# A change to a kernel

A Trainium2 kernel in raw Bass. Each change is traced through the code before it is run; then its result is given, and at the end why.

## The inputs

From the reference program:

~~~python
kernel_name = 'mk_early_fusion_d2_tok_img256_r4_4976a1'
~~~

The reference program's inputs, by name, type and shape:

~~~text
x: float32 [4, 64, 128, 64]
txt: float32 [4, 77, 64]
L0_tok_W: float32 [64, 1152]
L0_attn_pre_g: float32 [64]
L0_attn_pre_b: float32 [64]
L0_attn_post_g: float32 [64]
L0_attn_post_b: float32 [64]
L0_attn_norm_w: float32 [2, 64]
L0_attn_inproj_w: float32 [2, 512, 64]
L0_attn_conv_w: float32 [2, 256, 1, 4]
L0_attn_conv_b: float32 [2, 256]
L0_attn_xproj_w: float32 [2, 48, 256]
L0_attn_dtproj_w: float32 [2, 256, 16]
L0_attn_dtproj_b: float32 [2, 256]
L0_attn_A_log: float32 [2, 256, 16]
L0_attn_D_param: float32 [2, 256]
L0_attn_outproj_w: float32 [2, 64, 256]
L0_attn_normf_w: float32 [64]
L0_ffn_gamma: float32 [64]
L0_ffn_beta: float32 [64]
L0_ffn_Wr: float32 [64, 8]
L0_ffn_br: float32 [8]
L0_ffn_W1: float32 [8, 64, 128]
L0_ffn_b1: float32 [8, 128]
L0_ffn_W2: float32 [8, 128, 64]
L0_ffn_b2: float32 [8, 64]
L1_attn_A: float32 [64]
L1_attn_Bv: float32 [64]
L1_attn_C: float32 [64, 48]
L1_attn_M: float32 [48, 8, 1]
L1_attn_M_phi_plus: float32 [24, 64, 64]
L1_attn_M_phi_minus: float32 [24, 64, 64]
L1_ffn_router_w1: float32 [64, 32]
L1_ffn_router_b1: float32 [32]
L1_ffn_router_w2: float32 [32, 6]
L1_ffn_router_b2: float32 [6]
L1_ffn_expert_w1: float32 [6, 64, 64]
L1_ffn_expert_b1: float32 [6, 64]
L1_ffn_expert_w2: float32 [6, 64, 64]
L1_ffn_expert_b2: float32 [6, 64]
L1_ffn_expert_w3: float32 [6, 64, 64]
L1_ffn_expert_b3: float32 [6, 64]
~~~

## The kernel

This version passes the check below. Parts that the changes do not touch are left out, as marked.

~~~python
import concourse.bass as bass
import concourse.mybir as mybir
import numpy as np
from contextlib import ExitStack
BATCH, CH, TIME, VARS = 4, 64, 128, 64
TXT = 77
PATCH, STRIDE = 16, 8
NPATCH = (TIME + STRIDE - PATCH) // STRIDE + 1
FREQ = PATCH // 2 + 1
F = 64
TOK = VARS * NPATCH + TXT
CHK = 3
TC = TOK // CHK
PAIRCOLS = 2 * TOK
TILES = -(-PAIRCOLS // 128)
PADCOLS = TILES * 128
EPS = 1e-5
D, NS, R, KC = 256, 16, 16, 4
LAYERS = 2
SLOTS = BATCH * CHK
SW = TC + 4
E0, HID0 = 8, 128
SS, KF, KX = 64, 24, 8
CL = 8
NCH = -(-TOK // CL)
AW = CL - 1 + NCH * CL + 1
E1N, RH = 6, 32
XW = (TIME + STRIDE) // 2 * VARS
UW = 2 * TC
BIG = 1e30
SERIES_BELOW = 1.0 / 64
PD = 12
SKIP_AT = 7
POOL_GATE_AT = 5
PE_PIECE_AT, ACT_PIECE_AT, DVE_PIECE_AT = (1, 3, 5), (2, 4, 6, 9, 12), (7, 15, 20, 26, 28, 29)
V_PREG, V_PREB, V_POSTG, V_POSTB, V_NFW, V_G0, V_B0, V_RB1, V_A, V_BV = range(10)
M_CB, M_DTB, M_D, M_NW, M_A = 0, 2, 4, 6, 7
MCOLS = M_A + 2 * NS
W_U, W_G, W_X, W_DT, W_O, W_C = 0, 512, 768, 1024, 1280, 1664
W_SIZE = W_C + MCOLS + 1
V_EPS, V_EPS2 = 10, 11
V_SIZE = 12
C_SIZE = 416 + V_SIZE
E0_SIZE, E1_SIZE, ATT_SIZE = 2728, 3365, 320
def fusion_program(nc, t):
    fp32, bf16 = mybir.dt.float32, mybir.dt.bfloat16
    ALU, ACT, AX = mybir.AluOpType, mybir.ActivationFunctionType, mybir.AxisListType
    ds = bass.ds
    ctx = ExitStack()
    with ctx:
        def sb(name, shape, dt=fp32):
            return ctx.enter_context(nc.sbuf_tensor(name, shape, dt))
        def sem(name):
            return ctx.enter_context(nc.semaphore(name))
        H = sb("H", [128, PAIRCOLS])
        Z = sb("Z", [128, PADCOLS])
        big1 = sb("big1", [128, (2 * SLOTS + 1) * UW])
        X = big1[:, 0:BATCH * XW].rearrange("p (b m) -> p b m", b=BATCH)
        U = big1[:, 0:(SLOTS + 1) * UW]
        SG = big1[:, (SLOTS + 1) * UW:]
        QI = big1[:, 0:CL * 2048].rearrange("p (i d e) -> p i d e", i=CL, d=F // 2)
        big2 = sb("big2", [128, NCH * 128])
        HB = big2[:, 0:2 * NS * TC].rearrange("p (j t) -> p j t", j=2 * NS)
        cut = [2 * NS * TC]
        def scan_buffer(n):
            cut[0] += n
            return big2[:, cut[0] - n:cut[0]]
# ... lines 68 to 71 left out
        bcs = [scan_buffer(184).bitcast(bf16)[:, 0:TC] for _ in range(2)]
        dt_ = [scan_buffer(UW) for _ in range(2)]
        dtu = [scan_buffer(UW), sb("dtu1", [128, UW])[:, :]]
        SH = big2[:, :].rearrange("p (c b d) -> p c b d", c=NCH, b=BATCH)
        hn2 = sb("hn2", [128, max(SLOTS * SW, BATCH * AW)])
        LG = hn2[:, 0:AW * BATCH].rearrange("p (q b w) -> p q b w", q=2, b=2)
        nb = sb("nb", [128, 9 * TC])
# ... lines 79 to 88 left out
        ident, center, mean = (cst[:, 128 * i:128 * i + 128] for i in range(3))
# ... lines 90 to 95 left out
        psum = ctx.enter_context(nc.psum_tensor("psum", [128, 4096], fp32))
# ... lines 97 to 116 left out
        mphi = big1[0:48, 14254:18350]
        wv = mw[0][:, 0:1024].rearrange("p (c s) -> p c s", c=16)
        attc = mw[0][:, 1024:1024 + ATT_SIZE]
        cs, ct, m2 = attc[0:64, 0:48], attc[0:48, 48:112], attc[0:48, 112:120]
        cmask, acol, bcol = attc[:, 120:136], attc[:, 136:137], attc[:, 137:138]
        pw, ab, abr = attc[:, 138:147], attc[:, 147:155], attc[:, 155:163]
        abrep = attc[0:64, 163:291]
        gk = attc[0:48, 291:307].rearrange("p (q j) -> p q j", q=2)
        gfull = attc[0:48, 307:315]
        kf, km, kx = (mw[1][:, 256 * i:256 * i + 256].rearrange("p (m e) -> p m e", m=4)
                      for i in range(3))
        xt = nb[:, 0:2304].rearrange("p (k b q d) -> p k b q d", k=9, b=2, q=2)
        def wu(l):
            return mw[l][:, W_U:W_U + 512].rearrange("p (k d) -> p k d", k=2)
        def wx(l):
            return mw[l][:, W_X:W_X + 256].rearrange("p (k m) -> p k m", k=2)
        def wo(l, half, par):
            at = W_O + 192 * half + 64 * (1 - par)
            return mw[l][:, at:at + 128]
        def bank(i, n=TC):
            return psum[:, 512 * i:512 * i + n]
        def col(l, i):
            return mw[l][:, W_C + i:W_C + i + 1]
# ... lines 140 to 159 left out
        h1_ready, gelu_done, wrep, hs_done, e_out, h_e0 = (sem(n) for n in (
            "h1_ready", "gelu_done", "wrep", "hs_done", "e_out", "h_e0"))
        l1_ready, a1_done, l2_ready, a2_done, wrep1, hs1_done, e1_out, h_e1 = (sem(n) for n in (
            "l1_ready", "a1_done", "l2_ready", "a2_done", "wrep1", "hs1_done", "e1_out", "h_e1"))
        rh_mm, rh_done, lg_zero, lg_ready = (sem(n) for n in (
            "rh_mm", "rh_done", "lg_zero", "lg_ready"))
        g_mm, g_ready, kj_mm, kj_ready, q_mm, q_ready, p_mm, wv_ready = (sem(n) for n in (
            "g_mm", "g_ready", "kj_mm", "kj_ready", "q_mm", "q_ready", "p_mm", "wv_ready"))
        a_step, xt_mm, xt_ready, v_mm, st_step, f_out, h_att = (sem(n) for n in (
            "a_step", "xt_mm", "xt_ready", "v_mm", "st_step", "f_out", "h_att"))
        sel2_ready = sem("sel2_ready")
        T_SMALL = 1500
        centered, squared, var_ready = sem("centered"), sem("squared"), sem("var_ready")
# ... lines 173 to 181 left out
        CR_SCAN, CR_DBU, CR_HC, CR_YACC, CR_CC, CR_YOUT = 4, 4, 4, 4, 2, 3
        SETUP = 16 * 6
        t["r_soft"], t["r_top"] = 20 + 3, (14, 20 + 19)
        @block.sync
        def _(sp):
            for dst, src in ((cst[:, :], t["cst"]), (big2[0:18, 0:4096 + PATCH], t["w18"]),
                             (big2[:, 5120:7168], t["inp"]), (mw[0][:, :], t["mw0"]),
                             (mw[1][:, :], t["mw1"])):
                sp.dma_start(dst, src).then_inc(setup_loaded, 16)
            sp.dma_start(H[:, :].rearrange("p (b t) -> p b t", b=2)[:, :, VARS * NPATCH:],
                         t["txt"].rearrange("p (b t) -> p b t", b=2)).then_inc(setup_loaded, 16)
            for b in range(BATCH):
                sp.dma_start(X[:, b, :], t["x"][:, b * XW:(b + 1) * XW]).then_inc(xload[b], 16)
            sp.wait_ge(z_updated, 15)
            sp.dma_start(e0, t["e0"]).then_inc(e0_loaded, 16)
            sp.dma_start(mphi, t["mphi"]).then_inc(att_loaded, 16)
            sp.dma_start(attc[:, 0:138], t["att"]).then_inc(att_loaded, 16)
            sp.wait_ge(f_out, 1)
            sp.dma_start(big1[:, 0:E1_SIZE], t["e1"]).then_inc(e1_loaded, 16)
            sp.wait_ge(h_e1, 8)
            sp.dma_start(t["out"], H[:, :]).then_inc(stored, 16)
            sp.wait_ge(stored, 16)
        def scan_pool(pool, l):
            with pool.Fori(0, 2) as bp:
                for si in range(6):
                    s = 6 * bp + si
                    S = 12 * l + s
                    for j in range(2 * NS):
                        n = j // 2
                        if j % 2 == 0:
                            pool.wait_ge(ccopied, 193 * l + 16 * s + n + 1 + CR_CC)
                        pool.wait_ge(y_acc, 32 * S + j - 3 + CR_YACC)
                        pool.wait_ge(scanned, 32 * S + 2 * l + j + 1 + CR_SCAN)
                        nc.gpsimd.tensor_tensor(prod[j % 4], HB[:, j, :], csb[n % 2],
                                                ALU.mult).then_inc(hc_done, 1)
                        if j == POOL_GATE_AT:
                            pool.wait_ge(y_out, 2 * S + CR_YOUT)
                            g = big1[:, ds((SLOTS + s) * UW, UW)]
                            nc.gpsimd.tensor_tensor(g, g, y1, ALU.mult).then_inc(gated, 1)
            pool.wait_ge(y_out, 24 * (l + 1) + CR_YOUT)
            g = SG[:, 11 * UW:12 * UW]
            nc.gpsimd.tensor_tensor(g, g, y1, ALU.mult).then_inc(gated, 1)
        @block.gpsimd
        def _(pool):
            nc.gpsimd.memset(hn2[:, :], 0.0).then_inc(zeroed, 1)
            nc.gpsimd.memset(Z[:, PAIRCOLS:], 0.0).then_inc(zeroed, 1)
            for l in range(LAYERS):
                scan_pool(pool, l)
            pool.wait_ge(z_updated, 15)
            nc.gpsimd.memset(wtok, 0.0).then_inc(wtok_zero, 1)
            nc.gpsimd.memset(hn2[:, 0:BATCH * AW], 0.0).then_inc(lg_zero, 1)
            pool.wait_ge(h_att, 16)
            nc.gpsimd.memset(wtok, 0.0).then_inc(wtok_zero, 1)
        def norm_pe(pe, cn, rn, cmat, src, extra, emat):
            with pe.Fori(0, 2) as bp:
                for c in range(3):
                    pe.wait_ge(normed, 6 * cn + 3 * bp + c + 1)
                    nc.tensor.matmul(bank(c), cmat, src[:, ds(bp * TOK + c * TC, TC)],
                                     start=True, stop=True).then_inc(centered, 1)
                for c in range(3):
                    pe.wait_ge(squared, 6 * rn + 3 * bp + c + 1)
                    last = nc.tensor.matmul(bank(3 + c), mean, sq[c], start=True,
                                            stop=extra is None)
                    if extra is not None:
                        pe.wait_ge(zsq, 3 * bp + c + 1)
                        last = nc.tensor.matmul(bank(3 + c), emat, extra[c], start=False, stop=True)
                    last.then_inc(var_ready, 1)
# ... lines 249 to 287 left out
        def rep_b(pe, l, s, n, q):
            S = 12 * l + s
            pe.wait_ge(dbu_done, 32 * S + 2 * n - 2 + CR_DBU)
            if n == 0 or n == NS:
                pe.wait_ge(pre_dve, PD * (13 * l + s + (n // NS)) + 4)
            q = (q + n // NS) % 2
            nc.tensor.matmul(bank(2 + n % 2), sel[:, n % NS:n % NS + 1].broadcast_to([128, 128]),
                             bcs[q], start=True, stop=True).then_inc(brep, 1)
        def rep_c(pe, l, s, n, q):
            pe.wait_ge(ccopied, 193 * l + 16 * s + n + CR_CC)
            q = (q + n // NS) % 2
            m = NS + n % NS
            nc.tensor.matmul(bank(4), sel[:, m:m + 1].broadcast_to([128, 128]),
                             bcs[q], start=True, stop=True).then_inc(crep, 1)
        def scan_pe(pe, l):
# ... lines 303 to 308 left out
            with pe.Fori(0, 2) as bp:
                for si in range(6):
                    s, q = 6 * bp + si, si % 2
                    S = 12 * l + s
# ... lines 313 to 341 left out
        def spread_pe(pe, use):
            pe.wait_ge(wtok_ready, use + 1)
            for g in range(TILES):
                last = nc.tensor.matmul(psum[:, 512 + 128 * g:640 + 128 * g], wtok[:, g, :], ident,
                                        start=True, stop=True, skip_group_check=True)
            last.then_inc(wt_mm, 1)
        def experts0_pe(pe):
            pe.wait_ge(wt_split, 4)
            with pe.Fori(0, 3) as kk:
                for r in range(2):
# ... lines 352 to 356 left out
                    def down(u):
                        pe.wait_ge(hs_done, 16 * k + u + 1 + 4)
                        par = u % 2
                        nc.tensor.matmul(psum[64 * par:64 * par + 64,
                                              512 * (4 + r):512 * (4 + r) + TC],
                                         w2s[:, u // 2, :], hsc[u % 4], start=False, stop=u >= 14,
                                         skip_group_check=True).then_inc(e_out, 1)
                    for u in range(16):
                        e, par = u // 2, u % 2
# ... lines 366 to 385 left out
                    def second(e):
                        pe.wait_ge(a1_done, 6 * k + e + 1 + 2)
                        pe.wait_ge(a2_done, 6 * k + e - 1 + 2)
                        nc.tensor.matmul(bank(2 + e % 2), w123[:, 1, e, :], hid[e % 2], start=True,
                                         stop=True).then_inc(l2_ready, 1)
                        pe.wait_ge(hs1_done, 6 * k + e - 1 + 2)
                        nc.tensor.matmul(bank(4 + e % 2), sel2[:, e, :], wtb[:, cols], start=True,
                                         stop=True).then_inc(wrep1, 1)
                    def third(e):
                        pe.wait_ge(hs1_done, 6 * k + e + 1 + 2)
                        nc.tensor.matmul(bank(6 + r), w123[:, 2, e, :], hsc[2 + e % 2], start=False,
                                         stop=e == E1N - 1).then_inc(e1_out, 1)
# ... lines 398 to 405 left out
                            third(e - 2)
        def filter_pe(pe):
            pe.wait_ge(att_loaded, 32)
            pe.wait_ge(a_step, 17)
            pe.wait_ge(normed, 27)
            nc.tensor.matmul(psum[0:48, 0:8], cs, ab[0:64], start=True, stop=True).then_inc(g_mm, 1)
            nc.tensor.matmul(psum[:, 512:576], abrep, ident[0:64, 0:64], start=True,
                             stop=True).then_inc(p_mm, 1)
            for dp in range(2):
                for g in range(4):
                    mv = mphi.rearrange("o (d q e) -> o d q e", q=2, e=F)
                    last = nc.tensor.matmul(psum[64 * dp:64 * dp + 64,
                                                 512 * (2 + g):512 * (3 + g)],
                                            ct, mv[:, 8 * g:8 * g + 8, dp, :], start=True,
                                            stop=True)
            last.then_inc(q_mm, 1)
            pe.wait_ge(g_ready, 1)
            mv = mphi.rearrange("o (d e) -> o e d", e=F)
            for q in range(2):
                for e in range(F):
                    last = nc.tensor.matmul(psum[64 * q:64 * q + 64, 3584 + 8 * e:3592 + 8 * e],
                                            mv[:, e, :], gk[:, q, :], start=True, stop=True,
                                            skip_group_check=True)
            last.then_inc(kj_mm, 1)
            pe.wait_ge(wv_ready, 1)
            for k in range(9):
                if k >= 2:
                    pe.wait_ge(xt_ready, k - 1)
                for bp in range(2):
                    at = bp * TOK + 128 * k
                    last = nc.tensor.matmul(psum[:, 512 * (k % 2) + 128 * bp:
                                                 512 * (k % 2) + 128 * bp + 128],
                                            Z[:, at:at + 128], ident, start=True, stop=True,
                                            skip_group_check=True)
                last.then_inc(xt_mm, 1)
            pe.wait_ge(xt_ready, 9)
            pe.wait_ge(q_ready, 8)
            pe.wait_ge(kj_ready, 3)
            for k in range(9):
                if k >= 2:
                    pe.wait_ge(st_step, 16 * (k - 1) + 1)
                for c in range(min(16, NCH - 1 - 16 * k)):
                    for dp in range(2):
                        col_at = 2048 * (k % 2) + 128 * c
                        last = nc.tensor.matmul(
                            psum[64 * dp:64 * dp + 64, col_at:col_at + 128], wv[:, c, :],
                            xt[:, k, :, :, :].rearrange("p b q (d z) -> p (b q) d z", z=2)[
                                :, :, :, dp], start=True, stop=True, skip_group_check=True)
                last.then_inc(v_mm, 1)
            pe.wait_ge(st_step, NCH)
            pe.wait_ge(lg_ready, 24)
            for m in range(KX // 2):
                for i in range(CL):
                    wk = (kf if 2 * m < i else kx if 2 * m == i else km)[:, m, :]
                    for q in range(2):
                        base = CL - 1 + i - 2 * m
                        nc.tensor.matmul(
                            psum[64 * q:64 * q + 64, 512 * i:512 * i + 2 * NCH], wk,
                            LG[:, q, :, base:base + CL * (NCH - 1) + 1:CL], start=(m == 0),
                            stop=False, skip_group_check=True)
            for d in range(F // 2):
                for i in range(CL):
                    for q in range(2):
                        last = nc.tensor.matmul(
                            psum[64 * q:64 * q + 64, 512 * i:512 * i + 2 * NCH], QI[:, i, d, :],
                            SH[:, :, q:q + 3:2, d].rearrange("p c b -> p b c"), start=False,
                            stop=(d == F // 2 - 1), skip_group_check=True)
            last.then_inc(f_out, 1)
        @block.tensor
        def _(pe):
            pe.wait_ge(setup_loaded, SETUP)
# ... lines 477 to 515 left out
            experts0_pe(pe)
            pe.wait_ge(h_e0, 8)
            norm_pe(pe, 3, 5, center, H, None, None)
            filter_pe(pe)
            pe.wait_ge(h_att, 16)
            norm_pe(pe, 4, 6, center, H, None, None)
            pe.wait_ge(normed, 33)
            pe.wait_ge(e1_loaded, 16)
# ... lines 524 to 536 left out
            experts1_pe(pe)
        def root_act(act, g, c, scale, bias):
            act.wait_ge(var_ready, g + c + 1)
            nc.scalar.activation(lnv[c], bank(3 + c), ACT.Ln, bias=col_eps(bias),
                                 scale=scale).then_inc(ln_done, 1)
            act.wait_ge(ln_done, g + c + 1)
            nc.scalar.activation(rstd[c], lnv[c], ACT.Exp, scale=-0.5).then_inc(rstd_ready, 1)
        def col_eps(v):
            return vec[:, V_EPS:V_EPS + 1] if v == EPS else vec[:, V_EPS2:V_EPS2 + 1]
        def norm_act(act, cn, rn, scale, bias):
            with act.Fori(0, 2) as bp:
                for c in range(3):
                    act.wait_ge(centered, 6 * cn + 3 * bp + c + 1)
                    nc.scalar.activation(sq[c], bank(c), ACT.Square).then_inc(squared, 1)
                for c in range(3):
                    root_act(act, 6 * rn + 3 * bp, c, scale, bias)
# ... lines 553 to 590 left out
        def decay(act, l, s, j, q):
            S = 12 * l + s
            n, half = j // 2, j % 2
            act.wait_ge(scanned, 32 * S + 2 * l + j - 1 + CR_SCAN)
            nc.scalar.activation(bank(5 + j % 2), dt_[q][:, half * TC:(half + 1) * TC], ACT.Exp,
                                 scale=col(l, M_A + half * NS + n)).then_inc(da_ready, 1)
        def copy_c(act, l, s, n):
            act.wait_ge(crep, 193 * l + 16 * s + n + 1)
            act.wait_ge(hc_done, 32 * (12 * l + s) + 2 * n - 2 + CR_HC)
            nc.scalar.activation(csb[n % 2], bank(4), ACT.Identity).then_inc(ccopied, 1)
        def scan_act(act, l):
            for piece in range(5):
# ... lines 603 to 608 left out
            with act.Fori(0, 2) as bp:
                for si in range(6):
                    s, q = 6 * bp + si, si % 2
                    S = 12 * l + s
# ... lines 613 to 624 left out
                    for half in range(2):
                        act.wait_ge(y_acc, 32 * S + 31 + half + CR_YACC)
                        act.wait_ge(gated, 13 * l + s + 2)
                        nc.scalar.activation(y1[:, half * TC:(half + 1) * TC], bank(half),
                                             ACT.Identity).then_inc(y_out, 1)
                        decay(act, l, s + 1, 2 + half, 1 - q)
        def top2_act(act, use):
            act.wait_ge(r_step, t["r_top"][use])
            d = rt[:, T_SMALL + 36 * 4:T_SMALL + 36 * 5]
            nc.scalar.activation(d, d, ACT.Exp).then_inc(r_exp, 1)
        def spread_act(act, use):
            act.wait_ge(wt_mm, use + 1)
            nc.scalar.activation(wtf, psum[:, 512:512 + PADCOLS], ACT.Identity).then_inc(
                wt_copied, 1)
            nc.scalar.activation(wtb, psum[:, 512:512 + PADCOLS], ACT.Identity).then_inc(wt_cast, 1)
        def filter_act(act):
            act.wait_ge(a_step, 17)
            act.wait_ge(q_mm, 1)
            act.wait_ge(kj_mm, 1)
            for i in range(CL):
                nc.scalar.activation(QI[:, i, :, :], psum[:, 1024:3072].rearrange(
                    "p (d e) -> p d e", e=F), ACT.Identity,
                    scale=pw[:, i + 1:i + 2]).then_inc(q_ready, 1)
            for k in range(9):
                act.wait_ge(xt_mm, k + 1)
                nc.scalar.activation(xt[:, k, :, :, :], psum[:, 512 * (k % 2):512 * (k % 2) + 256]
                                     .rearrange("p (b q d) -> p b q d", b=2, q=2),
                                     ACT.Identity).then_inc(xt_ready, 1)
        @block.scalar
        def _(act):
            act.wait_ge(setup_loaded, SETUP)
            for l in range(LAYERS):
                a_cols = mw[l][:, W_C + M_A:W_C + MCOLS]
                nc.scalar.activation(a_cols, a_cols, ACT.Exp).then_inc(a_exp, 1)
            for bp in range(2):
                act.wait_ge(embedded, bp + 1)
                for nh in range(2):
                    dst = H[:, bp * TOK:bp * TOK + VARS * NPATCH].rearrange(
                        "p (v n) -> p n v", v=VARS)[:, 8 * nh:8 * nh + 8, :]
                    last = nc.scalar.activation(
                        dst, psum[:, 512 * (1 + 2 * bp + nh):512 * (2 + 2 * bp + nh)].rearrange(
                            "p (n v) -> p n v", v=VARS), ACT.Identity)
                last.then_inc(h_ready, 1)
            nc.scalar.preload_act_table_set("natural_log_exp_and_others")
            norm_act(act, 0, 0, 1.0 + EPS, EPS * EPS)
            for l in range(LAYERS):
                rms_act(act, l)
                scan_act(act, l)
            norm_act(act, 1, 3, 1.0, EPS * EPS)
            norm_act(act, 2, 4, 1.0 + EPS, EPS * EPS)
            top2_act(act, 0)
            spread_act(act, 0)
            with act.Fori(0, 3) as kk:
                for r in range(2):
                    k = 2 * kk + r
                    for u in range(16):
                        act.wait_ge(h1_ready, 16 * k + u + 1)
                        act.wait_ge(hs_done, 16 * k + u - 3 + 4)
                        nc.scalar.activation(hid[u % 4], bank(u % 2), ACT.Gelu,
                                             bias=b1c[:, u // 2:u // 2 + 1]).then_inc(gelu_done, 1)
            nc.scalar.preload_act_table_set("natural_log_exp_and_others")
            norm_act(act, 3, 5, 1.0, EPS)
            filter_act(act)
            norm_act(act, 4, 6, 1.0, EPS)
            for k in range(5):
                n = min(512, PADCOLS - 512 * k)
                act.wait_ge(rh_mm, k + 1)
                nc.scalar.activation(rhid[:, 512 * k:512 * k + n], bank(k, n), ACT.Relu,
                                     bias=rb1).then_inc(rh_done, 1)
            act.wait_ge(r_step, t["r_soft"])
            nc.scalar.activation(rt[:, 0:36 * E1N], rt[:, 0:36 * E1N], ACT.Exp).then_inc(r_exp, 1)
            top2_act(act, 1)
            spread_act(act, 1)
            with act.Fori(0, 3) as kk:
                for r in range(2):
                    k = 2 * kk + r
                    for e in range(E1N + 1):
                        if e < E1N:
                            act.wait_ge(l1_ready, 6 * k + e + 1)
                            act.wait_ge(l2_ready, 6 * k + e - 1 + 2)
                            nc.scalar.activation(hid[e % 2], bank(e % 2), ACT.Relu,
                                                 bias=eb12[:, e:e + 1]).then_inc(a1_done, 1)
                        if e >= 1:
                            f = e - 1
                            act.wait_ge(l2_ready, 6 * k + f + 1 + 2)
                            act.wait_ge(hs1_done, 6 * k + f - 1 + 2)
                            nc.scalar.activation(hid[2 + f % 2], bank(2 + f % 2), ACT.Relu,
                                                 bias=eb12[:, 6 + f:7 + f]).then_inc(a2_done, 1)
# ... lines 713 to 826 left out
        def drive(dve, l, s, j, q):
            S = 12 * l + s
            n, half = j // 2, j % 2
            dve.wait_ge(brep, 194 * l + 16 * s + n + 1)
            dve.wait_ge(scanned, 32 * S + 2 * l + j - 3 + CR_SCAN)
            if j == 0:
                dve.wait_ge(pre_dve, PD * (13 * l + s) + 12)
            nc.vector.tensor_tensor(dbu[j % 4],
                                    dtu[q][:, half * TC:(half + 1) * TC], bank(2 + n % 2),
                                    ALU.mult).then_inc(dbu_done, 1)
        def scan_dve(dve, l):
# ... lines 838 to 843 left out
            with dve.Fori(0, 2) as bp:
                for si in range(6):
                    s, q, first = 6 * bp + si, si % 2, si % 3 == 0
                    S = 12 * l + s
# ... lines 848 to 863 left out
        def out_dve(dve, l):
            with dve.Fori(0, 2) as bp:
                for c in range(3):
                    dve.wait_ge(outp_ready, 6 * l + 3 * bp + c + 1)
                    z = Z[:, ds(bp * TOK + c * TC, TC)]
                    nc.vector.tensor_tensor(z, z, bank(c), ALU.add).then_inc(z_updated, 1)
        r_count = [0]
        def route_dve(dve, use, n, br, idx):
            G = 2 * TILES
            def then(ins):
                r_count[0] += 1
                ins.then_inc(r_step, 1)
                dve.wait_ge(r_step, r_count[0])
            def wide(i):
                return rt[:, 288 * i:288 * i + G * n].rearrange("p (g e) -> p g e", e=n)
            def small(i):
                return rt[:, T_SMALL + 36 * i:T_SMALL + 36 * i + 36]
            def spread(v):
                return v.unsqueeze(2).broadcast_to([128, G, n])
# ... lines 883 to 894 left out
            def first(src, m, oh):
                then(nc.vector.tensor_reduce(small(m), src, AX.X, ALU.max))
                then(nc.vector.tensor_tensor(eq, src, spread(small(m)), ALU.is_equal))
                then(nc.vector.tensor_tensor(eq, eq, row(idx), ALU.mult))
                then(nc.vector.tensor_reduce(small(3), eq, AX.X, ALU.max))
                then(nc.vector.tensor_tensor(oh, eq, spread(small(3)), ALU.is_equal))
# ... lines 901 to 927 left out
        def filter_dve_weights(dve):
            n = [0]
            def then(ins):
                n[0] += 1
                ins.then_inc(a_step, 1)
                dve.wait_ge(a_step, n[0])
            dve.wait_ge(att_loaded, 32)
            nc.vector.memset(pw[:, 0:1], 1.0)
# ... lines 936 to 943 left out
            then(nc.vector.tensor_copy(abrep.rearrange("p (c i) -> p c i", c=16),
                                       abr[0:64].unsqueeze(1).broadcast_to([64, 16, 8])))
            then(nc.vector.memset(gfull, 0.0))
        def filter_dve(dve):
            dve.wait_ge(g_mm, 1)
            nc.vector.tensor_tensor(gfull, psum[0:48, 0:8], m2, ALU.add).then_inc(a_step, 1)
            dve.wait_ge(a_step, 18)
            for q in range(2):
                nc.vector.tensor_copy(gk[:, q, 0:4], gfull[:, q:q + 7:2])
                last = nc.vector.tensor_copy(gk[:, q, 4:8], m2[:, q:q + 7:2])
            last.then_inc(g_ready, 1)
            dve.wait_ge(p_mm, 1)
            nc.vector.tensor_tensor(
                wv, psum[:, 512:576].unsqueeze(1).broadcast_to([128, 16, 64]),
                cmask.unsqueeze(2).broadcast_to([128, 16, 64]), ALU.mult).then_inc(wv_ready, 1)
            dve.wait_ge(kj_mm, 1)
            kp = psum[:, 3584:4096].rearrange("p (e f m) -> p f m e", e=F, f=2)
            nc.vector.tensor_copy(kf, kp[:, 0, :, :]).then_inc(kj_ready, 1)
            nc.vector.tensor_copy(km, kp[:, 1, :, :]).then_inc(kj_ready, 1)
            nc.vector.tensor_copy(kx[0:64], kp[0:64, 0, :, :])
            nc.vector.tensor_copy(kx[64:128], kp[64:128, 1, :, :]).then_inc(kj_ready, 1)
            nc.vector.memset(SH[:, 0, :, :], 0.0).then_inc(st_step, 1)
            for c in range(NCH - 1):
                if c % 16 == 0:
                    dve.wait_ge(v_mm, c // 16 + 1)
                dve.wait_ge(st_step, c + 1)
                at = 2048 * (c // 16 % 2) + 128 * (c % 16)
                nc.vector.scalar_tensor_tensor(
                    SH[:, c + 1, :, :].rearrange("p b d -> p (b d)"),
                    SH[:, c, :, :].rearrange("p b d -> p (b d)"), pw[:, 8:9],
                    psum[:, at:at + 128], ALU.mult, ALU.add).then_inc(st_step, 1)
            dve.wait_ge(f_out, 1)
            for i in range(CL):
                n = NCH if i < TOK - CL * (NCH - 1) else NCH - 1
                for bp in range(2):
                    at = bp * TOK + i
                    h = H[:, at:at + CL * (n - 1) + 1:CL]
                    nc.vector.tensor_tensor(h, h, psum[:, 512 * i + NCH * bp:
                                                       512 * i + NCH * bp + n],
                                            ALU.add).then_inc(h_att, 1)
        @block.vector
        def _(dve):
            steps = [0]
            def then(ins):
                steps[0] += 1
                ins.then_inc(dve_step, 1)
                dve.wait_ge(dve_step, steps[0])
# ... lines 991 to 1001 left out
            dve.wait_ge(patch_w_ready, 1)
            nc.vector.tensor_copy(gt, psum[:, 0:512].rearrange("p (f j) -> p j f", j=8)).then_inc(
                patch_w_copied, 1)
            then(nc.vector.tensor_copy(sel[:, :], selc))
# ... lines 1006 to 1160 left out
def kernel(**inputs):
# ... lines 1162 to 1166 left out
    t = {k: nc.dram_tensor("in_" + k, v.shape, _mybir.dt.float32, kind="ExternalInput").ap()
         for k, v in arrays.items()}
    t["out"] = nc.dram_tensor("out_h", (128, PAIRCOLS), _mybir.dt.float32,
# ... lines 1170 to 1175 left out
~~~

## The check

Each version is built for the chip and then run in the instruction-level simulator with its race detector on. The run must end, and the outputs must be finite and agree with the reference within bounds. A version can fail by a data race, a semaphore race, a deadlock, NaN or inf, wrong values, a read of memory that it has not written, or a refusal by the build. The simulator fills memory that was never written with NaN and refuses most reads of bytes that still belong to an earlier tile.

## Change 1, to the kernel above

~~~diff
--- before.py
+++ after.py
@@ -32,7 +32,7 @@
 PD = 12
 SKIP_AT = 7
 POOL_GATE_AT = 5
-PE_PIECE_AT, ACT_PIECE_AT, DVE_PIECE_AT = (1, 3, 5), (2, 4, 6, 9, 12), (7, 15, 20, 26, 28, 29)
+PE_PIECE_AT, ACT_PIECE_AT, DVE_PIECE_AT = (1, 3, 5), (2, 4, 6, 8, 11), (7, 14, 18, 24, 26, 28)
 V_PREG, V_PREB, V_POSTG, V_POSTB, V_NFW, V_G0, V_B0, V_RB1, V_A, V_BV = range(10)
 M_CB, M_DTB, M_D, M_NW, M_A = 0, 2, 4, 6, 7
 MCOLS = M_A + 2 * NS
@@ -41,7 +41,7 @@
 V_EPS, V_EPS2 = 10, 11
 V_SIZE = 12
 C_SIZE = 416 + V_SIZE
-E0_SIZE, E1_SIZE, ATT_SIZE = 2728, 3365, 320
+E0_SIZE, E1_SIZE, ATT_SIZE = 2728, 3365, 400
 def fusion_program(nc, t):
     fp32, bf16 = mybir.dt.float32, mybir.dt.bfloat16
     ALU, ACT, AX = mybir.AluOpType, mybir.ActivationFunctionType, mybir.AxisListType
@@ -58,7 +58,8 @@
         X = big1[:, 0:BATCH * XW].rearrange("p (b m) -> p b m", b=BATCH)
         U = big1[:, 0:(SLOTS + 1) * UW]
         SG = big1[:, (SLOTS + 1) * UW:]
-        QI = big1[:, 0:CL * 2048].rearrange("p (i d e) -> p i d e", i=CL, d=F // 2)
+        QB = big1[:, 0:2 * F * SS].rearrange("p (s q e) -> p s q e", s=SS, q=2)
+        ZS = big1[:, 2 * F * SS:(2 * F + NCH) * SS].rearrange("p (c s) -> p c s", s=SS)
         big2 = sb("big2", [128, NCH * 128])
         HB = big2[:, 0:2 * NS * TC].rearrange("p (j t) -> p j t", j=2 * NS)
         cut = [2 * NS * TC]
@@ -72,7 +73,8 @@
         bcs = [scan_buffer(184).bitcast(bf16)[:, 0:TC] for _ in range(2)]
         dt_ = [scan_buffer(UW) for _ in range(2)]
         dtu = [scan_buffer(UW), sb("dtu1", [128, UW])[:, :]]
-        SH = big2[:, :].rearrange("p (c b d) -> p c b d", c=NCH, b=BATCH)
+        SH = big2[:, :].rearrange("p (b s c) -> p b s c", b=2, s=SS)
+        ZT = big2[:, :].rearrange("p (b g m) -> p b g m", b=2, m=128)
         hn2 = sb("hn2", [128, max(SLOTS * SW, BATCH * AW)])
         LG = hn2[:, 0:AW * BATCH].rearrange("p (q b w) -> p q b w", q=2, b=2)
         nb = sb("nb", [128, 9 * TC])
@@ -123,6 +125,7 @@
         abrep = attc[0:64, 163:291]
         gk = attc[0:48, 291:307].rearrange("p (q j) -> p q j", q=2)
         gfull = attc[0:48, 307:315]
+        a8row, apair = attc[:, 315:379], attc[:, 379:395]
         kf, km, kx = (mw[1][:, 256 * i:256 * i + 256].rearrange("p (m e) -> p m e", m=4)
                       for i in range(3))
         xt = nb[:, 0:2304].rearrange("p (k b q d) -> p k b q d", k=9, b=2, q=2)
@@ -163,10 +166,13 @@
             "l1_ready", "a1_done", "l2_ready", "a2_done", "wrep1", "hs1_done", "e1_out", "h_e1"))
         rh_mm, rh_done, lg_zero, lg_ready = (sem(n) for n in (
             "rh_mm", "rh_done", "lg_zero", "lg_ready"))
-        g_mm, g_ready, kj_mm, kj_ready, q_mm, q_ready, p_mm, wv_ready = (sem(n) for n in (
-            "g_mm", "g_ready", "kj_mm", "kj_ready", "q_mm", "q_ready", "p_mm", "wv_ready"))
-        a_step, xt_mm, xt_ready, v_mm, st_step, f_out, h_att = (sem(n) for n in (
-            "a_step", "xt_mm", "xt_ready", "v_mm", "st_step", "f_out", "h_att"))
+        g_mm, g_ready, kj_mm, kj_ready, p_mm, wv_ready = (sem(n) for n in (
+            "g_mm", "g_ready", "kj_mm", "kj_ready", "p_mm", "wv_ready"))
+        qb_zero, q_mm, q_even, q_odd = (sem(n) for n in ("qb_zero", "q_mm", "q_even", "q_odd"))
+        a_step, xt_mm, xt_ready, v_mm, v_copied, state_done, taps_mm, z_mm, z_copied = (
+            sem(n) for n in ("a_step", "xt_mm", "xt_ready", "v_mm", "v_copied", "state_done",
+                             "taps_mm", "z_mm", "z_copied"))
+        zt_mm, zt_copied, f_out, h_att = (sem(n) for n in ("zt_mm", "zt_copied", "f_out", "h_att"))
         sel2_ready = sem("sel2_ready")
         T_SMALL = 1500
         centered, squared, var_ready = sem("centered"), sem("squared"), sem("var_ready")
@@ -196,7 +202,7 @@
             sp.dma_start(e0, t["e0"]).then_inc(e0_loaded, 16)
             sp.dma_start(mphi, t["mphi"]).then_inc(att_loaded, 16)
             sp.dma_start(attc[:, 0:138], t["att"]).then_inc(att_loaded, 16)
-            sp.wait_ge(f_out, 1)
+            sp.wait_ge(z_mm, SS)
             sp.dma_start(big1[:, 0:E1_SIZE], t["e1"]).then_inc(e1_loaded, 16)
             sp.wait_ge(h_e1, 8)
             sp.dma_start(t["out"], H[:, :]).then_inc(stored, 16)
@@ -230,7 +236,9 @@
             pool.wait_ge(z_updated, 15)
             nc.gpsimd.memset(wtok, 0.0).then_inc(wtok_zero, 1)
             nc.gpsimd.memset(hn2[:, 0:BATCH * AW], 0.0).then_inc(lg_zero, 1)
-            pool.wait_ge(h_att, 16)
+            pool.wait_ge(h_e0, 8)
+            nc.gpsimd.memset(big1[:, 0:2 * F * SS], 0.0).then_inc(qb_zero, 1)
+            pool.wait_ge(h_att, 22)
             nc.gpsimd.memset(wtok, 0.0).then_inc(wtok_zero, 1)
         def norm_pe(pe, cn, rn, cmat, src, extra, emat):
             with pe.Fori(0, 2) as bp:
@@ -406,27 +414,37 @@
                             third(e - 2)
         def filter_pe(pe):
             pe.wait_ge(att_loaded, 32)
-            pe.wait_ge(a_step, 17)
+            pe.wait_ge(a_step, 20)
             pe.wait_ge(normed, 27)
             nc.tensor.matmul(psum[0:48, 0:8], cs, ab[0:64], start=True, stop=True).then_inc(g_mm, 1)
-            nc.tensor.matmul(psum[:, 512:576], abrep, ident[0:64, 0:64], start=True,
-                             stop=True).then_inc(p_mm, 1)
-            for dp in range(2):
-                for g in range(4):
-                    mv = mphi.rearrange("o (d q e) -> o d q e", q=2, e=F)
-                    last = nc.tensor.matmul(psum[64 * dp:64 * dp + 64,
-                                                 512 * (2 + g):512 * (3 + g)],
-                                            ct, mv[:, 8 * g:8 * g + 8, dp, :], start=True,
-                                            stop=True)
-            last.then_inc(q_mm, 1)
+            nc.tensor.matmul(psum[:, 512:576], abrep, ident[0:64, 0:64], start=True, stop=True,
+                             skip_group_check=True)
+            nc.tensor.matmul(psum[:, 576:640], pw[0:64, 8:9].broadcast_to([64, 128]),
+                             ident[0:64, 0:64], start=True, stop=True,
+                             skip_group_check=True).then_inc(p_mm, 1)
+            mv = mphi.rearrange("o (d e) -> o e d", e=F)
+            def q_group(g):
+                if g >= 4:
+                    pe.wait_ge(q_even, g - 3)
+                    pe.wait_ge(q_odd, g - 3)
+                for e in range(8):
+                    for q in range(2):
+                        at = 512 * (2 + g % 4) + SS * e
+                        last = nc.tensor.matmul(psum[64 * q:64 * q + 64, at:at + SS],
+                                                mv[:, 8 * g + e, :], ct, start=True, stop=True,
+                                                skip_group_check=True)
+                last.then_inc(q_mm, 1)
+            for g in range(4):
+                q_group(g)
             pe.wait_ge(g_ready, 1)
-            mv = mphi.rearrange("o (d e) -> o e d", e=F)
-            for q in range(2):
-                for e in range(F):
+            for e in range(F):
+                for q in range(2):
                     last = nc.tensor.matmul(psum[64 * q:64 * q + 64, 3584 + 8 * e:3592 + 8 * e],
                                             mv[:, e, :], gk[:, q, :], start=True, stop=True,
                                             skip_group_check=True)
             last.then_inc(kj_mm, 1)
+            for g in range(4, 8):
+                q_group(g)
             pe.wait_ge(wv_ready, 1)
             for k in range(9):
                 if k >= 2:
@@ -438,39 +456,75 @@
                                             Z[:, at:at + 128], ident, start=True, stop=True,
                                             skip_group_check=True)
                 last.then_inc(xt_mm, 1)
-            pe.wait_ge(xt_ready, 9)
-            pe.wait_ge(q_ready, 8)
+            pe.wait_ge(q_even, 8)
+            pe.wait_ge(q_odd, 8)
+            for g in range(4):
+                for k in range(9):
+                    v = 9 * g + k
+                    if g == 0:
+                        pe.wait_ge(xt_ready, k + 1)
+                    if v >= 2:
+                        pe.wait_ge(v_copied, v - 1)
+                    n = min(16, NCH - 1 - 16 * k)
+                    nc.tensor.matmul(
+                        bank(2 + v % 2, 32 * n), xt[:, k, g // 2, :, :].rearrange(
+                            "p q d -> p (q d)"), wv[:, 0:n, 32 * (g % 2):32 * (g % 2) + 32],
+                        start=True, stop=True).then_inc(v_mm, 1)
+            def mix_states(bp):
+                for g in range(SS // 2):
+                    i = SS // 2 * bp + g
+                    pe.wait_ge(state_done, 2 * i + 2)
+                    if i >= 2:
+                        pe.wait_ge(z_copied, i - 1)
+                    for k in range(2):
+                        at = 512 * (6 + i % 2) + NCH * k
+                        last = nc.tensor.matmul(
+                            psum[:, at:at + NCH], QB[:, 2 * g + k, :, :].rearrange(
+                                "p q e -> p (q e)"), SH[:, bp, 2 * g + k, :], start=True,
+                            stop=True, skip_group_check=True)
+                    last.then_inc(z_mm, 1)
+            def transpose_mixed(bp):
+                pe.wait_ge(z_copied, SS // 2 * (bp + 1))
+                for g in range(18):
+                    i = 18 * bp + g
+                    if i >= 2:
+                        pe.wait_ge(zt_copied, i - 1)
+                    for k in range(min(4, NCH // 2 - 4 * g)):
+                        c = 2 * (4 * g + k)
+                        at = 512 * (i % 2) + 128 * k
+                        last = nc.tensor.matmul(
+                            psum[:, at:at + 128], ZS[:, c:c + 2, :].rearrange("p c s -> p (c s)"),
+                            ident, start=True, stop=True, skip_group_check=True)
+                    last.then_inc(zt_mm, 1)
+            def token_outputs(bp):
+                pe.wait_ge(zt_copied, 18 * (bp + 1))
+                for g in range(NCH // 2):
+                    at = 512 * (2 + 3 * bp) + 16 * g
+                    last = nc.tensor.matmul(psum[:, at:at + 16], ZT[:, bp, g, :], apair,
+                                            start=True, stop=True, skip_group_check=True)
+                last.then_inc(f_out, 1)
+            mix_states(0)
             pe.wait_ge(kj_ready, 3)
-            for k in range(9):
-                if k >= 2:
-                    pe.wait_ge(st_step, 16 * (k - 1) + 1)
-                for c in range(min(16, NCH - 1 - 16 * k)):
-                    for dp in range(2):
-                        col_at = 2048 * (k % 2) + 128 * c
-                        last = nc.tensor.matmul(
-                            psum[64 * dp:64 * dp + 64, col_at:col_at + 128], wv[:, c, :],
-                            xt[:, k, :, :, :].rearrange("p b q (d z) -> p (b q) d z", z=2)[
-                                :, :, :, dp], start=True, stop=True, skip_group_check=True)
-                last.then_inc(v_mm, 1)
-            pe.wait_ge(st_step, NCH)
             pe.wait_ge(lg_ready, 24)
-            for m in range(KX // 2):
-                for i in range(CL):
+            for i in range(CL):
+                if i >= 2:
+                    pe.wait_ge(h_att, 2 * (i - 1))
+                for m in range(KX // 2):
                     wk = (kf if 2 * m < i else kx if 2 * m == i else km)[:, m, :]
                     for q in range(2):
                         base = CL - 1 + i - 2 * m
-                        nc.tensor.matmul(
-                            psum[64 * q:64 * q + 64, 512 * i:512 * i + 2 * NCH], wk,
+                        at = 512 * (4 + i % 2)
+                        last = nc.tensor.matmul(
+                            psum[64 * q:64 * q + 64, at:at + 2 * NCH], wk,
                             LG[:, q, :, base:base + CL * (NCH - 1) + 1:CL], start=(m == 0),
-                            stop=False, skip_group_check=True)
-            for d in range(F // 2):
-                for i in range(CL):
-                    for q in range(2):
-                        last = nc.tensor.matmul(
-                            psum[64 * q:64 * q + 64, 512 * i:512 * i + 2 * NCH], QI[:, i, d, :],
-                            SH[:, :, q:q + 3:2, d].rearrange("p c b -> p b c"), start=False,
-                            stop=(d == F // 2 - 1), skip_group_check=True)
-            last.then_inc(f_out, 1)
+                            stop=(m == KX // 2 - 1), skip_group_check=True)
+                last.then_inc(taps_mm, 1)
+            transpose_mixed(0)
+            mix_states(1)
+            pe.wait_ge(h_att, 16)
+            token_outputs(0)
+            transpose_mixed(1)
+            token_outputs(1)
         @block.tensor
         def _(pe):
             pe.wait_ge(setup_loaded, SETUP)
@@ -517,7 +571,7 @@
             pe.wait_ge(h_e0, 8)
             norm_pe(pe, 3, 5, center, H, None, None)
             filter_pe(pe)
-            pe.wait_ge(h_att, 16)
+            pe.wait_ge(h_att, 22)
             norm_pe(pe, 4, 6, center, H, None, None)
             pe.wait_ge(normed, 33)
             pe.wait_ge(e1_loaded, 16)
@@ -638,18 +692,35 @@
                 wt_copied, 1)
             nc.scalar.activation(wtb, psum[:, 512:512 + PADCOLS], ACT.Identity).then_inc(wt_cast, 1)
         def filter_act(act):
-            act.wait_ge(a_step, 17)
-            act.wait_ge(q_mm, 1)
-            act.wait_ge(kj_mm, 1)
-            for i in range(CL):
-                nc.scalar.activation(QI[:, i, :, :], psum[:, 1024:3072].rearrange(
-                    "p (d e) -> p d e", e=F), ACT.Identity,
-                    scale=pw[:, i + 1:i + 2]).then_inc(q_ready, 1)
+            act.wait_ge(qb_zero, 1)
+            def q_even_group(g):
+                act.wait_ge(q_mm, g + 1)
+                nc.scalar.activation(QB[0:64, :, 0, 8 * g:8 * g + 8], psum[
+                    0:64, 512 * (2 + g % 4):512 * (3 + g % 4)].rearrange("p (e s) -> p s e", e=8),
+                    ACT.Identity).then_inc(q_even, 1)
+            for g in range(8):
+                q_even_group(g)
             for k in range(9):
                 act.wait_ge(xt_mm, k + 1)
                 nc.scalar.activation(xt[:, k, :, :, :], psum[:, 512 * (k % 2):512 * (k % 2) + 256]
                                      .rearrange("p (b q d) -> p b q d", b=2, q=2),
                                      ACT.Identity).then_inc(xt_ready, 1)
+            for v in range(36):
+                g, k = v // 9, v % 9
+                n = min(16, NCH - 1 - 16 * k)
+                act.wait_ge(v_mm, v + 1)
+                nc.scalar.activation(
+                    SH[:, g // 2, 32 * (g % 2):32 * (g % 2) + 32, 16 * k + 1:16 * k + 1 + n],
+                    bank(2 + v % 2, 32 * n).rearrange("p (c s) -> p s c", s=32),
+                    ACT.Identity).then_inc(v_copied, 1)
+            for i in range(SS):
+                g = i % (SS // 2)
+                act.wait_ge(z_mm, i + 1)
+                if i == SS // 2:
+                    act.wait_ge(zt_mm, 18)
+                nc.scalar.activation(
+                    ZS[:, :, 2 * g:2 * g + 2], bank(6 + i % 2, 2 * NCH).rearrange(
+                        "p (k c) -> p c k", k=2), ACT.Identity).then_inc(z_copied, 1)
         @block.scalar
         def _(act):
             act.wait_ge(setup_loaded, SETUP)
@@ -944,42 +1015,67 @@
             then(nc.vector.tensor_copy(abrep.rearrange("p (c i) -> p c i", c=16),
                                        abr[0:64].unsqueeze(1).broadcast_to([64, 16, 8])))
             then(nc.vector.memset(gfull, 0.0))
+            then(nc.vector.memset(apair, 0.0))
+            then(nc.vector.tensor_copy(apair[0:64, 0:8], pw[0:64, 1:9]))
+            then(nc.vector.tensor_copy(apair[64:128, 8:16], pw[64:128, 1:9]))
         def filter_dve(dve):
             dve.wait_ge(g_mm, 1)
             nc.vector.tensor_tensor(gfull, psum[0:48, 0:8], m2, ALU.add).then_inc(a_step, 1)
-            dve.wait_ge(a_step, 18)
+            dve.wait_ge(a_step, 21)
             for q in range(2):
                 nc.vector.tensor_copy(gk[:, q, 0:4], gfull[:, q:q + 7:2])
                 last = nc.vector.tensor_copy(gk[:, q, 4:8], m2[:, q:q + 7:2])
             last.then_inc(g_ready, 1)
             dve.wait_ge(p_mm, 1)
+            nc.vector.tensor_copy(a8row, psum[:, 576:640]).then_inc(a_step, 1)
             nc.vector.tensor_tensor(
                 wv, psum[:, 512:576].unsqueeze(1).broadcast_to([128, 16, 64]),
                 cmask.unsqueeze(2).broadcast_to([128, 16, 64]), ALU.mult).then_inc(wv_ready, 1)
-            dve.wait_ge(kj_mm, 1)
-            kp = psum[:, 3584:4096].rearrange("p (e f m) -> p f m e", e=F, f=2)
-            nc.vector.tensor_copy(kf, kp[:, 0, :, :]).then_inc(kj_ready, 1)
-            nc.vector.tensor_copy(km, kp[:, 1, :, :]).then_inc(kj_ready, 1)
-            nc.vector.tensor_copy(kx[0:64], kp[0:64, 0, :, :])
-            nc.vector.tensor_copy(kx[64:128], kp[64:128, 1, :, :]).then_inc(kj_ready, 1)
-            nc.vector.memset(SH[:, 0, :, :], 0.0).then_inc(st_step, 1)
-            for c in range(NCH - 1):
-                if c % 16 == 0:
-                    dve.wait_ge(v_mm, c // 16 + 1)
-                dve.wait_ge(st_step, c + 1)
-                at = 2048 * (c // 16 % 2) + 128 * (c % 16)
-                nc.vector.scalar_tensor_tensor(
-                    SH[:, c + 1, :, :].rearrange("p b d -> p (b d)"),
-                    SH[:, c, :, :].rearrange("p b d -> p (b d)"), pw[:, 8:9],
-                    psum[:, at:at + 128], ALU.mult, ALU.add).then_inc(st_step, 1)
-            dve.wait_ge(f_out, 1)
+            dve.wait_ge(qb_zero, 1)
+            for g in range(8):
+                dve.wait_ge(q_mm, g + 1)
+                nc.vector.tensor_copy(QB[64:128, :, 1, 8 * g:8 * g + 8], psum[
+                    64:128, 512 * (2 + g % 4):512 * (3 + g % 4)].rearrange(
+                        "p (e s) -> p s e", e=8)).then_inc(q_odd, 1)
+                if g == 3:
+                    dve.wait_ge(kj_mm, 1)
+                    kp = psum[:, 3584:4096].rearrange("p (e f m) -> p f m e", e=F, f=2)
+                    nc.vector.tensor_copy(kf, kp[:, 0, :, :]).then_inc(kj_ready, 1)
+                    nc.vector.tensor_copy(km, kp[:, 1, :, :]).then_inc(kj_ready, 1)
+                    nc.vector.tensor_copy(kx[0:64], kp[0:64, 0, :, :])
+                    nc.vector.tensor_copy(kx[64:128], kp[64:128, 1, :, :]).then_inc(kj_ready, 1)
+            for bp in range(2):
+                nc.vector.memset(SH[:, bp, :, 0:1], 0.0).then_inc(a_step, 1)
+            dve.wait_ge(a_step, 24)
+            for g in range(4):
+                dve.wait_ge(v_copied, 9 * (g + 1))
+                for i in range(32):
+                    n = 32 * (g % 2) + i
+                    line = SH[:, g // 2, n, :]
+                    nc.vector.tensor_tensor_scan(
+                        line, a8row[:, n:n + 1].broadcast_to([128, NCH]), line, 0.0, ALU.mult,
+                        ALU.add).then_inc(state_done, 1)
             for i in range(CL):
                 n = NCH if i < TOK - CL * (NCH - 1) else NCH - 1
+                dve.wait_ge(taps_mm, i + 1)
                 for bp in range(2):
                     at = bp * TOK + i
                     h = H[:, at:at + CL * (n - 1) + 1:CL]
-                    nc.vector.tensor_tensor(h, h, psum[:, 512 * i + NCH * bp:
-                                                       512 * i + NCH * bp + n],
+                    nc.vector.tensor_tensor(h, h, psum[:, 512 * (4 + i % 2) + NCH * bp:
+                                                       512 * (4 + i % 2) + NCH * bp + n],
+                                            ALU.add).then_inc(h_att, 1)
+            for bp in range(2):
+                for g in range(18):
+                    i, n = 18 * bp + g, min(4, NCH // 2 - 4 * g)
+                    dve.wait_ge(zt_mm, i + 1)
+                    nc.vector.tensor_copy(ZT[:, bp, 4 * g:4 * g + n, :], bank(
+                        i % 2, 128 * n).rearrange("p (k m) -> p k m", m=128)).then_inc(zt_copied, 1)
+                dve.wait_ge(f_out, bp + 1)
+                dve.wait_ge(h_att, 16)
+                for c in range(3):
+                    n = min(512, TOK - 512 * c)
+                    h = H[:, bp * TOK + 512 * c:bp * TOK + 512 * c + n]
+                    nc.vector.tensor_tensor(h, h, bank(2 + 3 * bp + c, n),
                                             ALU.add).then_inc(h_att, 1)
         @block.vector
         def _(dve):
~~~

### Trace

1. The hunks, in order.
   - `ACT_PIECE_AT` and `DVE_PIECE_AT` move some scan slots earlier. `ATT_SIZE` goes from 320 to 400 columns of `mw[0]`.
   - `QI` becomes `QB` and `ZS` in `big1`. `SH` is relaid, and `ZT` overlays it in `big2`. `a8row` and `apair` are cut from `attc`.
   - Semaphores are replaced (`q_ready` and `st_step` go, ten come). SP waits on `z_mm`. Pool gains a QB memset, and its wait becomes `h_att` 22.
   - `filter_pe`, `filter_act` and `filter_dve` are rewritten, using all eight PSUM banks. The weights routine gains three steps.

2. Sizes. NPATCH=16, TOK=1101, TC=367, NCH=138, UW=734.
   - `big1` has 25*734=18350 columns. QB is 0:8192 and ZS is 8192:17024 (138*64=8832).
   - `big2` has 17664 columns. SH is 2*64*138=17664 and ZT is 2*69*128=17664; both fit.
   - `attc` ends at 1424 inside `mw[0]`; 379+16=395 fits in 400. The printed `wo` view shares those columns; its uses lie in lines left out. No SBUF tensor grows.

3. Piece positions. ACT 9→8 and 12→11, with DVE 15→14 and later ones 1 or 2 earlier. The consumers, `scan_act` and `scan_dve`, are partly left out. The printed waits (`pre_dve ... + 4`, `+ 12`) count the pieces' increments, not positions, and the order of the pieces among themselves is unchanged on each engine. No fault is shown.

4. Does ZS overlap live `mphi` (big1 14254:18350, partitions 0:48)? Yes in bytes. The first ZS write waits `z_mm` 1. That matmul follows every `q_group` and the kj loop on PE, where matmuls complete in program order by the Trainium skill (TensorE). The last reads of `mphi` are over.

5. QB. Pool waits `h_e0` 8, the same wait PE uses for experts0, then zeroes 0:8192. ACT and DVE both wait `qb_zero` before writing halves `[0:64,:,0]` and `[64:128,:,1]`. The off-diagonal blocks stay zero. PE waits `q_even` 8 and `q_odd` 8 before reading. SP's e1 load into 0:3365 waits `z_mm` 64: 32 groups times two pairs, the last QB read. Closed.

6. Counts on `a_step`. The passing code used 17, then 18. Three new `then` calls give 20; gfull gives 21; `a8row` 22; two memsets 24. The waits 20, 21 and 24 match. All increments are DVE's. `apair` is zeroed, waited on, then filled from `pw[:,1:9]` in two halves, and PE waits 20.

7. `a8row`: the matmul of `pw[0:64, 8:9]` broadcast against `ident` gives out[p,s]=pw[s,8]. The two start=True outputs sit in bank 1 at 512:576 and 576:640. The second clears bits, not data, and neither accumulates. DVE reads after `p_mm`; `xt_mm` overwrites bank 1 only after `wv_ready`, which is behind the `a8row` read on DVE.

8. Q groups. g=0..3 go to banks 2..5. g=4 waits `q_even` 1 and `q_odd` 1, so bank 2 is drained; g=7 waits 4, bank 5. ACT reads partitions 0:64 and DVE 64:128 of one bank at once. Is that a bank conflict? The Trainium skill on PSUM puts the conflict at bank × quadrant, and these quadrants differ. DVE's wait on `kj_mm` after `q_odd` 4 is met because PE issues kj before g=4 and needs only `g_ready`, given earlier. No cycle.

9. V phase. v=0 uses bank 2 and v=1 bank 3; v=2 waits `v_copied` 1, v=35 waits 34. For k=8, n=9 and 288 columns; otherwise 512. Chunks written are 1..128 and 129..137; column 0 is memset. Every SH byte is written before the scans, which wait `v_copied` 9, 18, 27, 36 and `a_step` 24. The scan gives 0 at column 0, then a8*state+v, the old recurrence; in place, each input element is taken at its own output position.

10. Mixing. Pair i waits `state_done` 2i+2: i=0 needs 2, i=31 needs 64, i=63 needs 128. Banks are 6 and 7; i=2 waits `z_copied` 1. Does i=1 overwrite bank 7 before kj is copied, since `kj_ready` 3 is waited later? DVE makes those copies between `q_odd` 4 and 5, and PE already waited `q_odd` 8. Closed. ACT reads 276 columns as (k c), matching offset 138k.

11. Taps. i uses bank 4+i%2; i=2 waits `h_att` 2, i=7 waits 12: the two adds of i-2 done. The prior Q data in banks 4 and 5 were drained. m=0 starts, m=3 stops.

12. ZT over SH. bp=0 covers columns 0:8832, exactly SH[:,0]. DVE's first copy waits `zt_mm` 1, behind `z_copied` 32, so all SH[:,0] reads are over. For bp=1, `zt_mm` 19 follows `z_copied` 64. ACT's reuse of ZS at i=32 waits `zt_mm` 18, the end of bp 0's transposes. The last group g=17 has one transpose (69-68). Banks 0 and 1 were freed by `xt_ready` 9.

13. Token outputs. bp 0 fills banks 2..4 and bp 1 banks 5..7, 1104 columns each; steps of 16 divide 512. Banks 2 and 3: ACT's v=34,35 copies precede `state_done` 128, waited in `mix_states(1)`. Bank 4: `h_att` 16. Banks 5..7: `h_att` 16 and `z_copied` 64. DVE reads 512, 512, 77 columns after `f_out`. `apair` gives tokens 8c+i with a^(i+1), as the old scale did.

14. Deadlock walk. ACT finishes v copies without DVE's scans; DVE scans; PE mixes bp 0 with ACT; PE taps and DVE alternate; transposes and ZT copies alternate; ACT passes `zt_mm` 18; PE mixes bp 1, waits `h_att` 16, outputs; DVE's `f_out` 1 is met before transposes of bp 1 need `zt_copied` 17. `h_att` ends at 16+6=22, matching Pool and PE.

15. Operands. Stationaries are at most 128 columns, `apair` spans 128 rows, PSUM writes are fp32, and Pool touches no PSUM. ACT order keeps Identity within the same place. The semaphore total is net +8; the total is not printed.

16. Weighing: no fault was found. The riskiest access is ZS reused over `mphi` and between batch pairs, closed by `act.wait_ge(z_mm, i + 1)` and `act.wait_ge(zt_mm, 18)`. The residue is in the hidden scan pieces and views. The forecast is a pass.

Verdict before the run: it passes the check (chance of passing: 83 in 100).

### Result

The version passed the check.

## Why change 1 passed

A near version failed with a data race:

~~~text
RaceCondition: Serialization hazard (Pool instruction with Q7 core 4 writing SBUF partitions 64-79 then Pool instruction with Q7 core 0 writing SBUF partitions 64-79): the earlier instruction is Pool instruction #804 and engine Pool is only synchronized with Pool instructions through #803 when the current instruction issues; two Q7 cores both reading, or both writing, the same 16 SBUF partitions at the same time can corrupt data and hang the Pool engine (seen on trn2 hardware). Make the Pool engine wait for the earlier instruction's completion before it issues the current one.
Earlier instruction:
[cut]
~~~

From that version to this one:

~~~diff
--- before.py
+++ after.py
@@ -238,6 +238,5 @@
             nc.gpsimd.memset(hn2[:, 0:BATCH * AW], 0.0).then_inc(lg_zero, 1)
             pool.wait_ge(h_e0, 8)
-            nc.gpsimd.memset(QB[0:64, :, 1, :], 0.0).then_inc(qb_zero, 1)
-            nc.gpsimd.memset(QB[64:128, :, 0, :], 0.0).then_inc(qb_zero, 1)
+            nc.gpsimd.memset(big1[:, 0:2 * F * SS], 0.0).then_inc(qb_zero, 1)
             pool.wait_ge(h_att, 22)
             nc.gpsimd.memset(wtok, 0.0).then_inc(wtok_zero, 1)
@@ -694,5 +693,5 @@
             nc.scalar.activation(wtb, psum[:, 512:512 + PADCOLS], ACT.Identity).then_inc(wt_cast, 1)
         def filter_act(act):
-            act.wait_ge(qb_zero, 2)
+            act.wait_ge(qb_zero, 1)
             def q_even_group(g):
                 act.wait_ge(q_mm, g + 1)
@@ -1033,4 +1032,5 @@
                 wv, psum[:, 512:576].unsqueeze(1).broadcast_to([128, 16, 64]),
                 cmask.unsqueeze(2).broadcast_to([128, 16, 64]), ALU.mult).then_inc(wv_ready, 1)
+            dve.wait_ge(qb_zero, 1)
             for g in range(8):
                 dve.wait_ge(q_mm, g + 1)
~~~

The easiest place to break was the new Pool memset beside its Pool neighbours. Just before it, `nc.gpsimd.memset(hn2[:, 0:BATCH * AW], 0.0)` covers all 128 partitions, so core 4 writes 64-79. The `pool.wait_ge(h_e0, 8)` between them is not shown to wait for that memset, which signals only `lg_zero`. The line that keeps it right is `nc.gpsimd.memset(big1[:, 0:2 * F * SS], 0.0)`: it also starts at partition 0 and spans 128, so each core meets only its own 16 partitions.

The near version wrote `QB[64:128, :, 0, :]`. Cores count from the operand's start, so core 0 wrote 64-79, as the message says. The earlier core-4 write cannot be `QB[0:64, :, 1, :]`, which uses cores 0-3; it is likely the `hn2` memset, since the earlier instruction's text is cut. The deciding rule, that two cores may not both write the same 16 partitions without a wait, comes from the message. The Trainium skill's GPSIMD page supports it: consecutive Pool instructions are no barrier between cores.

The full memset also covers `QB[64:128, :, 1, :]`, which DVE fills. The added `dve.wait_ge(qb_zero, 1)` orders that; ACT's count falls from 2 to 1 with the single increment.

On a chip. No chip run of this version is shown, and a pass in the simulator leaves that open.

The trace in hindsight. The forecast was right. Step 5 came nearest: it closed the memset against its ACT, DVE, PE and SP users, and named both `qb_zero` waits. It did not look at the Pool instruction before the memset or count Q7 cores, which is where the near version failed; step 15 checked only that Pool touches no PSUM. Step 16 ranked ZS reuse as the riskiest access instead. Steps 2, 3 and 15 rested partly on left-out lines (the uses of other views of `mw[0]`, the scan pieces, the semaphore total); in the simulator the pass settles the doubts about them.

To carry over. When a change adds a Pool memset, compare its start partition with that of any earlier Pool instruction not yet waited for: a start at 64 after one at 0 that spans all 128 partitions puts different Q7 cores on the same 16 partitions.
